# A change to a kernel

A Trainium2 kernel in raw Bass. Each change is traced through the code before it is run; then its result is given, and at the end why.

## The inputs

From the reference program:

~~~python
kernel_name = 'mk_lm_tower_d1_tok_ids512_r4_a87ce0'
~~~

The reference program's inputs, by name, type and shape:

~~~text
x: int32 [16, 128]
L0_tok_emb_2: float32 [25000, 128]
L0_tok_emb_3: float32 [25000, 128]
L0_tok_emb_4: float32 [25000, 128]
L0_tok_proj_w: float32 [128, 384]
L0_tok_proj_b: float32 [128]
L0_attn_Wq: float32 [128, 128]
L0_attn_bq: float32 [128]
L0_attn_Wk: float32 [128, 128]
L0_attn_bk: float32 [128]
L0_attn_Wv: float32 [128, 128]
L0_attn_bv: float32 [128]
L0_attn_Wo: float32 [128, 128]
L0_attn_bo: float32 [128]
L0_ffn_gate_weight: float32 [1, 128, 8]
L0_ffn_experts: float32 [8, 128, 128]
~~~

## The kernel

This version passes the check below. Parts that the changes do not touch are left out, as marked.

~~~python
from contextlib import ExitStack
import concourse.bass as bass
from concourse import mybir
F32 = mybir.dt.float32
BF16 = mybir.dt.bfloat16
F16 = mybir.dt.float16
I32 = mybir.dt.int32
U32 = mybir.dt.uint32
ALU = mybir.AluOpType
ACT = mybir.ActivationFunctionType
AX = mybir.AxisListType
P = 128
T, S, D = 16, 128, 128
H = 8
HD = D // H
NG = 3
VOCAB = 25000
E = 8
CAP = S // E
SUPER = 4
TPS = 4
SPT = P // T
SPS = SPT * TPS
SINKHORN_ITERS = 8
LN_EPS = 1e-5
GATE_EPS = 1e-6
ROUND = float(3 * 2 ** 22)
# ... lines 28 to 41 stand in the diff
C_SIN = C_COS + T
C_ALL_OF_ROW = C_SIN + T
# ... lines 44 to 47 left out
class Chain:
    def __init__(self, eng, sem, per=0):
        self.eng, self.sem, self.per, self.n = eng, sem, per, 0
    def begin(self):
        self.n = 0
    def step(self, ins, k=0):
        self.n += 1
        ins.then_inc(self.sem, 1)
        self.eng.wait_ge(self.sem, k * self.per + self.n)
def wait_freed(eng, sem, count):
    if not (isinstance(count, int) and count == 0):
        eng.wait_ge(sem, count)
def lm_layer(nc, x_win, emb_2, emb_3, emb_4, weights, experts, bias_rows, consts, rope, pick, edge, out):
    with ExitStack() as ctx:
        def sb(name, shape, dt=F32):
            return ctx.enter_context(nc.sbuf_tensor(name, shape, dt))
        def sem(name):
            return ctx.enter_context(nc.semaphore(name))
        def halves(name, shape):
            return [sb(name + "_hi", shape, F16), sb(name + "_lo", shape, F16)]
        w_sb = sb("w_sb", [P, W_ALL])
        c_sb = sb("c_sb", [P, C_ALL])
        rope_h = sb("rope_h", [P, 2, T, 32], F16)
        pick_sb = sb("pick_sb", [P, 2, T * SPS], F16)
        edge_sb = sb("edge_sb", [P, NG, T])
        mean_of = sb("mean_of", [P, P], F16)
        later_bf = sb("later_bf", [P, P], BF16)
# ... lines 75 to 90 stand in the diff
        xnT = halves("xnT", [P, SPS, T])
        wq_rot = halves("wq_rot", [P, T, D])
        wk_rot = halves("wk_rot", [P, T, D])
        b_rot = sb("b_rot", [P, 2, T])
        b_rotT = halves("b_rotT", [P, D])
        QT = sb("QT", [P, 2, SPS, T], F16)
        KT = halves("KT", [P, SPS, T])
# ... lines 98 to 106 left out
        h2 = sb("h2", [P, TPS, D])
        x2 = sb("x2", [P, TPS, D])
        x2T = halves("x2T", [P, T, S])
        stats = [sb(f"stats{n}", [P, TPS, 6]) for n in range(2)]
        mean = [sb(f"mean{n}", [P, TPS]) for n in range(2)]
        mdiff = [sb(f"mdiff{n}", [P, TPS]) for n in range(2)]
        var_eps = [sb(f"var_eps{n}", [P, TPS]) for n in range(2)]
        lnv = [sb(f"lnv{n}", [P, TPS]) for n in range(2)]
# ... lines 115 to 120 stand in the diff
        KA = sb("KA", [P, P])
        KAT = sb("KAT", [P, P])
# ... lines 123 to 141 left out
        onehotT = sb("onehotT", [P, T, S], F16)
# ... lines 143 to 146 left out
        bank = [ctx.enter_context(nc.psum_tensor(f"bank{n}", [P, 512], F32)) for n in range(8)]
        PV, HX, QB, KB, VB, SB, PB = (0, 1), 2, 3, 4, 5, 6, 7
        EMBT = (*PV, QB, KB)
        h2_dram = nc.dram_tensor("h2_scratch", (S * T, D), F32, kind="Internal").ap()
        x2_dram = nc.dram_tensor("x2_scratch", (S * T, D), F32, kind="Internal").ap()
        ident = c_sb[:, C_IDENT:C_IDENT + P]
        group = c_sb[:, C_GROUP:C_GROUP + 8]
# ... lines 154 to 161 stand in the diff
        w_hi, w_lo = sem("w_hi"), sem("w_lo")
# ... lines 163 to 176 stand in the diff
        scores_done, shifted, probs_ready = sem("scores_done"), sem("shifted"), sem("probs_ready")
# ... lines 178 to 185 stand in the diff
            sem(n) for n in ("logits_done", "ka_ready", "kaT_done", "kb_ready"))
        r_ready, colsum_done, c_ready, rowsum_done, sink_step = (
            sem(n) for n in ("r_ready", "colsum_done", "c_ready", "rowsum_done", "sink_step"))
        scaled_ready, rowsumB_done, top_step, m_ready, later_done = (
            sem(n) for n in ("scaled_ready", "rowsumB_done", "top_step", "m_ready", "later_done"))
        slot_ready, wg_ready, slotT_done, onehot_ready = (
            sem(n) for n in ("slot_ready", "wg_ready", "slotT_done", "onehot_ready"))
        xg_done, xg_hi, xg_lo, ohT_done, ohT_copied = (
            sem(n) for n in ("xg_done", "xg_hi", "xg_lo", "ohT_done", "ohT_copied"))
        yT_done, yT_copied, y_done, y_hi, y_lo, scat_done, res_ready = (
# ... lines 196 to 211 stand in the diff
            sp.dma_start(exp_sb[:, :, :], experts).then_inc(exp_in, 16)
            with sp.Fori(0, SUPER) as k:
                rows = bass.ds(k * (TPS * P), TPS * P)
# ... lines 215 to 220 stand in the diff
            sp.wait_ge(h2_stored, 16 * SUPER)
            sp.dma_start(h2s[:, :, :], h2_dram.rearrange("(s t) d -> s t d", t=T)).then_inc(h2s_in, 16)
            for c in range(NCH):
                sp.wait_ge(res_ready, c + 1)
                sp.dma_start(out[c * CHUNK:(c + 1) * CHUNK, :, :].rearrange("b s d -> s b d"),
                             res[:, c * CHUNK:(c + 1) * CHUNK, :]).then_inc(out_stored, 16)
            sp.wait_ge(out_stored, 16 * NCH)
        @block.gpsimd
        def _(pool):
            tables = (emb_2, emb_3, emb_4)
            def gather(k):
                for i in range(TPS):
                    if k > 0:
                        pool.wait_ge(embT_done, TPS * (k - 1) + i + 1)
# ... lines 235 to 238 left out
                    for n in range(NG):
# ... lines 240 to 243 left out
                            bass.IndirectOffsetOnAxis(ap=idx_all[:, tile, n:n + 1], axis=0),
                            bounds_check=VOCAB - 1, oob_is_err=False).then_inc(gathered[i], 16)
# ... lines 246 to 252 stand in the diff
            gather(0)
            pool.wait_ge(brow_in, 16)
# ... lines 255 to 263 left out
        def _(act):
            def guess_rstd(n, k):
                act.wait_ge(var_ready[n], k + 1)
# ... lines 267 to 283 stand in the diff
                act.activation(xnT[0][:, :, :], bank[HX][:, :].rearrange("p (s t) -> p s t", t=T),
                               ACT.Copy).then_inc(xnT_hi, 1)
            def take_q(k):
                act.wait_ge(q_done, k + 1)
                wait_freed(act, qx_v, k)
                act.activation(QT[:, 0, :, :].rearrange("p s t -> p t s"), bank[QB][:, :].rearrange("p (t s) -> p t s", t=T),
                               ACT.Copy).then_inc(q_hi, 1)
            def take_k(k):
                act.wait_ge(k_done, k + 1)
                wait_freed(act, scores_done, k)
                act.activation(KT[0][:, :, :].rearrange("p s t -> p t s"), bank[KB][:, :].rearrange("p (t s) -> p t s", t=T),
                               ACT.Copy).then_inc(k_hi, 1)
# ... lines 296 to 300 left out
            def take_v(k):
                act.wait_ge(v_done, k + 1)
                wait_freed(act, pv_done, k)
                act.activation(V1[0][:, :, :, 0:HD], bank[VB][:, :].rearrange("p (i g d) -> p i g d", i=TPS, d=HD),
                               ACT.Copy).then_inc(v_hi, 1)
            def exps(k):
                act.wait_ge(shifted, k + 1)
                act.activation(prob[:, :, :], prob[:, :, :], ACT.Exp, scale=1 / UP ** 2).then_inc(probs_ready, 1)
            def take_p(k):
                act.wait_ge(PT_done, k + 1)
                wait_freed(act, px_v, k)
                act.activation(PT[:, 0, :, :], bank[PB][:, :].rearrange("p (a t) -> p a t", t=T), ACT.Copy).then_inc(PT_hi, 1)
# ... lines 313 to 317 left out
            def copy_attnT(k):
                act.wait_ge(attnT_done, k + 1)
                act.activation(attnT[0][:, :, :], bank[SB][:, :].rearrange("p (i d) -> p i d", d=D),
                               ACT.Copy).then_inc(attnT_hi, 1)
            def copy_x2T(k):
                act.wait_ge(x2T_done, k + 1)
                dst = x2T[0][:, :, k * SPS:(k + 1) * SPS] if isinstance(k, int) else x2T[0][:, :, bass.ds(k * SPS, SPS)]
                act.activation(dst.rearrange("p t s -> p s t"), bank[VB][:, :].rearrange("p (s t) -> p s t", t=T),
# ... lines 326 to 357 stand in the diff
                take_p(k)
                if before:
                    copy_x2T(k - 1)
                mask_p(k)
                if a_next:
                    take_q(k + 1)
                    take_k(k + 1)
                    mask_q(k + 1)
# ... lines 366 to 378 stand in the diff
            act.wait_ge(exp_in, 16)
            act.activation(exp_h[0][:, :, :], exp_sb[:, :, :], ACT.Copy, scale=UP).then_inc(exp_hi, 1)
# ... lines 381 to 384 left out
            act.activation(x2s_h[0][:, :, :], x2s[:, :, :], ACT.Copy).then_inc(x2s_hi, 1)
            for step in range(NCH + 2):
                if step < NCH:
                    c = step
                    act.wait_ge(xg_done, c + 1)
                    if c >= 2:
# ... lines 391 to 396 stand in the diff
                    act.activation(yT[:, c % 2, :, :, :].rearrange("p b e j -> p e b j"),
                                   bank[3][:, :].rearrange("p (e b j) -> p e b j", b=CHUNK, e=E), ACT.Copy).then_inc(yT_copied, 1)
                if 2 <= step:
                    c = step - 2
# ... lines 401 to 407 stand in the diff
            def product(dst, w, x, start=True, stop=True):
# ... lines 409 to 418 stand in the diff
                rows, w0 = slice(32 * j, 32 * j + 32), (W_Q, W_K)[n]
                product(bank[4 + j][:, :], [w_h[part][rows, w0:w0 + D] for part in range(2)],
                        [rope_h[rows, part, :, :] for part in range(2)]).then_inc(rope_mm, 1)
            def turn(k, i):
                pe.wait_ge(gathered[i], (k + 1) * (16 * NG))
                if i < 2:
                    if not isinstance(k, int) or k > 1:
                        pe.wait_ge(attn_ready, k - 1)
                else:
                    wait_freed(pe, (q_lo, k_lo)[i - 2], k)
# ... lines 429 to 448 stand in the diff
            def rotated(n, b, w, done):
                for part in range(2):
                    pe.matmul(bank[b][:, :], b_rotT[part][:, :], pick_sb[:, n, :], start=(part == 0), stop=False)
                for t in range(T):
                    ins = product(bank[b][:, t * SPS:(t + 1) * SPS], [w[part][:, t, :] for part in range(2)],
                                  [xnT[part][:, :, t] for part in range(2)], start=False, stop=(t == T - 1))
                ins.then_inc(done, 1)
            def query_key(k):
                pe.wait_ge(xnT_hi, k + 1)
                pe.wait_ge(xnT_lo, k + 1)
                rotated(0, QB, wq_rot, q_done)
                rotated(1, KB, wk_rot, k_done)
            def value(k):
                wait_freed(pe, v_lo, k)
# ... lines 463 to 469 stand in the diff
                                  [w_h[part][:, W_V:W_V + D] for part in range(2)], start=False, stop=(i == TPS - 1))
                ins.then_inc(v_done, 1)
            def scores(k):
# ... lines 473 to 476 left out
                for s in range(SPS):
                    ins = product(bank[SB][:, s * T:(s + 1) * T],
                                  [Qx[:, part, s, :, :].rearrange("p g t -> p (g t)") for part in range(2)],
                                  [KT[part][:, s, :] for part in range(2)])
# ... lines 481 to 486 stand in the diff
                else:
                    pe.wait_ge(v_lo, k + 2)
                for i in range(TPS):
                    ins = pe.transpose(bank[VB][:, i * D:(i + 1) * D], x2[:, i, :], ident)
                ins.then_inc(x2T_done, 1)
            def transpose_prob(k):
                pe.wait_ge(probs_ready, k + 1)
                wait_freed(pe, h2_ready, k)
# ... lines 495 to 514 left out
            def project_out(k):
                pe.wait_ge(attnT_hi, k + 1)
                pe.wait_ge(attnT_lo, k + 1)
                for i in range(TPS):
                    ins = product(bank[PB][:, i * D:(i + 1) * D], [attnT[part][:, i, :] for part in range(2)],
                                  [w_h[part][:, W_O:W_O + D] for part in range(2)])
# ... lines 521 to 552 stand in the diff
                transpose_prob(k)
                if before:
                    transpose_x2(k - 1)
                if a_next:
                    query_key(k + 1)
                weigh_v(k)
                if a_next:
                    value(k + 1)
                transpose_attn(k)
                if emb_next:
                    for i in range(TPS):
# ... lines 564 to 571 stand in the diff
            with pe.Fori(1, SUPER - 2) as k:
                supertile(k, True, True, True)
# ... lines 574 to 576 left out
            pe.wait_ge(x2T_hi, SUPER)
            pe.wait_ge(x2T_lo, SUPER)
# ... lines 579 to 583 left out
            pe.transpose(bank[1][:, 0:P], KA[:, :], ident).then_inc(kaT_done, 1)
# ... lines 585 to 597 left out
            pe.transpose(bank[5][:, 0:P], slot[:, :], ident).then_inc(slotT_done, 1)
            pe.wait_ge(wg_ready, 1)
            pe.transpose(bank[6][:, 0:P], wgate[:, :], ident).then_inc(slotT_done, 1)
# ... lines 601 to 606 left out
            def gather(c):
# ... lines 608 to 618 left out
                if c >= 2:
                    pe.wait_ge(ohT_copied, c - 1)
# ... lines 621 to 623 left out
                ins.then_inc(ohT_done, 1)
            def apply_experts(c):
# ... lines 626 to 629 left out
                w = CHUNK * CAP
                for e in range(E):
                    ins = product(bank[3][:, e * w:(e + 1) * w], [exp_h[part][:, e, :] for part in range(2)],
                                  [xg[part][:, c % 2, e, :, :] for part in range(2)])
# ... lines 634 to 643 stand in the diff
                pe.wait_ge(y_hi, c + 1)
                pe.wait_ge(y_lo, c + 1)
                pe.wait_ge(ohT_copied, c + 1)
                if c >= 1:
                    pe.wait_ge(res_ready, c)
                for b in range(CHUNK):
                    for part in range(2):
                        ins = pe.matmul(bank[5][:, b * D:(b + 1) * D], onehotT[:, c * CHUNK + b, :],
                                        y[part][:, c % 2, b, :], start=(part == 0), stop=(part == 1))
                ins.then_inc(scat_done, 1)
            for step in range(NCH + 3):
                if step < NCH:
# ... lines 656 to 665 stand in the diff
            def mod_vocab(v):
                ids.step(dve.tensor_scalar(quot[:, :], v, 1.0 / VOCAB, 0.5 / VOCAB - 0.5, ALU.mult, ALU.add))
                ids.step(dve.tensor_scalar(quot[:, :], quot[:, :], ROUND, -ROUND, ALU.add, ALU.add))
                ids.step(dve.scalar_tensor_tensor(v, quot[:, :], -float(VOCAB), v, ALU.mult, ALU.add))
            def emit(n):
                dve.tensor_tensor(idx_all[:, :, n], gram[:, n, :], edge_sb[:, n, :], ALU.add).then_inc(idx_ready, 1)
            def shift_in(dst, prev, byte):
                ids.step(dve.scalar_tensor_tensor(dst, prev, 64.0, byte, ALU.mult, ALU.add))
            dve.wait_ge(x_in, 32)
# ... lines 675 to 687 left out
            setup.step(dve.memset(mean_of[:, :], 1.0 / P))
            for part, value in ((0, 1.0), (1, 0.0)):
                setup.step(dve.memset(V1[part][:, :, :, HD:HD + 1], value))
# ... lines 691 to 701 stand in the diff
                setup.step(dve.tensor_scalar(b_rot[:, n, :], c_sb[:, C_COS:C_COS + T],
                                             w_sb[:, W_BIAS + n:W_BIAS + n + 1], scale, ALU.mult, ALU.mult))
                setup.step(dve.tensor_scalar(rden[:, n, :], c_sb[:, C_SIN:C_SIN + T],
                                             w_sb[:, W_BIAS + 2 + n:W_BIAS + 3 + n], scale, ALU.mult, ALU.mult))
                ins = dve.tensor_tensor(b_rot[:, n, :], b_rot[:, n, :], rden[:, n, :], ALU.add)
            ins.then_inc(setup_done, 1)
            def ln_stats(n, k, src):
# ... lines 709 to 711 left out
            def ln_variance(n, k):
# ... lines 713 to 724 left out
                dve.tensor_tensor(var_eps[n][:, :], var_eps[n][:, :], mdiff[n][:, :], ALU.add).then_inc(var_ready[n], 1)
            def ln_refine(n, k):
                dve.wait_ge(rstd0_ready[n], k + 1)
                dve.scalar_tensor_tensor(nwt[n][:, :], rstd0[n][:, :], -0.5, rstd0[n][:, :], ALU.mult, ALU.mult)\
                    .then_inc(ln_step[n], 1)
                dve.wait_ge(ln_step[n], k * LN_STEPS + 4)
                dve.tensor_tensor(nwt[n][:, :], nwt[n][:, :], var_eps[n][:, :], ALU.mult).then_inc(ln_step[n], 1)
                dve.wait_ge(ln_step[n], k * LN_STEPS + 5)
                dve.scalar_tensor_tensor(rstd[n][:, :], nwt[n][:, :], 1.5, rstd0[n][:, :], ALU.add, ALU.mult)\
# ... lines 734 to 740 stand in the diff
            LN_STEPS = 6
# ... lines 742 to 751 stand in the diff
            def take_xnT(k):
                low(xnT[1][:, :, :], bank[HX][:, :].rearrange("p (s t) -> p s t", t=T), xnT[0][:, :, :], xnT_hi, k + 1, xnT_lo)
            def take_q(k):
                wait_freed(dve, qx_a, k)
                low(QT[:, 1, :, :].rearrange("p s t -> p t s"), bank[QB][:, :].rearrange("p (t s) -> p t s", t=T),
# ... lines 757 to 770 left out
            def shift(k):
                dve.wait_ge(scores_done, k + 1)
                sc = bank[SB][:, :].rearrange("p (s t) -> p s t", t=T)
                dve.tensor_reduce(smax[:, :], sc, AX.X, ALU.max).then_inc(max_done, 1)
                dve.wait_ge(max_done, k + 1)
                dve.tensor_tensor(prob[:, :, :], sc, smax[:, :].unsqueeze(2).to_broadcast([P, SPS, T]),
                                  ALU.subtract).then_inc(shifted, 1)
# ... lines 778 to 786 left out
            def normalise(k):
                dve.wait_ge(pv_done, k + 1)
                o = [bank[PV[n]][:, 0:2 * H * (HD + 1)].rearrange("p (a d) -> p a d", d=HD + 1) for n in range(2)]
                for n in range(2):
                    ins = dve.reciprocal(rden[:, n, :], o[n][:, :, HD])
                ins.then_inc(rden_done, 1)
                dve.wait_ge(rden_done, k + 1)
                for n in range(2):
                    ins = dve.tensor_tensor(attn[:, 2 * n:2 * n + 2, :].rearrange("p i (g d) -> p (i g) d", d=HD),
                                            o[n][:, :, 0:HD], rden[:, n, :].unsqueeze(2).to_broadcast([P, 2 * H, HD]),
                                            ALU.mult)
                ins.then_inc(attn_ready, 1)
# ... lines 799 to 801 left out
            def residual(k):
                dve.wait_ge(wo_done, k + 1)
                dve.wait_ge(hb_done, k + 1)
                wait_freed(dve, h2_stored, k * 16)
                wait_freed(dve, x2_stored, k * 16)
                src = hb[:, k * TPS:(k + 1) * TPS, :] if isinstance(k, int) else hb[:, bass.ds(k * TPS, TPS), :]
                dve.scalar_tensor_tensor(h2[:, :, :], bank[PB][:, :].rearrange("p (i d) -> p i d", d=D), 1 / UP ** 2, src,
                                         ALU.mult, ALU.add).then_inc(h2_ready, 1)
                dve.wait_ge(h2_ready, k + 1)
                ln_stats(1, k, h2)
            def take_rope(n, j):
                dve.wait_ge(rope_hi, 4 * n + j + 1)
                w = (wq_rot, wk_rot)[n]
                dve.scalar_tensor_tensor(w[1][:, :, 32 * j:32 * j + 32],
# ... lines 816 to 826 stand in the diff
            stats_h(0)
            ln_variance(0, 0)
            ln_refine(0, 0)
            ln_apply(0, 0, h, xn, xn_ready)
            take_xnT(0)
            take_q(0)
# ... lines 833 to 839 stand in the diff
            ln_refine(0, 1)
            ln_apply(0, 1, h, xn, xn_ready)
            def take_x2T(k):
                cols = slice(k * SPS, (k + 1) * SPS) if isinstance(k, int) else bass.ds(k * SPS, SPS)
                low(x2T[1][:, :, cols].rearrange("p t s -> p s t"), bank[VB][:, :].rearrange("p (s t) -> p s t", t=T),
                    x2T[0][:, :, cols].rearrange("p t s -> p s t"), x2T_hi, k + 1, x2T_lo)
            def supertile(k, before, a_next, emb_next):
# ... lines 847 to 852 left out
                if a_next:
                    take_q(k + 1)
                    mask_q(k + 1, range(MASKS_V))
                normalise(k)
                if a_next:
                    take_k(k + 1)
# ... lines 859 to 878 stand in the diff
            dve.wait_ge(exp_hi, 1)
            dve.scalar_tensor_tensor(exp_h[1][:, :, :].rearrange("p e d -> p (e d)"), exp_sb[:, :, :].rearrange("p e d -> p (e d)"),
                                     UP, exp_h[0][:, :, :].rearrange("p e d -> p (e d)"), ALU.mult,
                                     ALU.subtract).then_inc(exp_lo, 1)
            dve.tensor_copy(later_bf[:, :], c_sb[:, C_LATER:C_LATER + P])
            dve.tensor_copy(ident_h[:, :], ident).then_inc(split_done, 1)
# ... lines 885 to 889 left out
            dve.tensor_scalar(KA[:, :], bank[0][:, 0:P], 1 / UP, GATE_EPS, ALU.mult, ALU.max).then_inc(ka_ready, 1)
# ... lines 891 to 894 left out
            with dve.Fori(0, SINKHORN_ITERS - 1) as n:
# ... lines 896 to 898 left out
                dve.tensor_tensor(Cj[:, :], cinv16[:, :], row_of, ALU.mult).then_inc(c_ready, 1)
# ... lines 900 to 906 left out
            dve.tensor_scalar(scaled[:, :], all_of_row, cinv[:, 0:1], None, ALU.mult).then_inc(scaled_ready, 1)
# ... lines 908 to 919 left out
            dve.tensor_tensor(slot[:, :], pos[:, :], win[:, :], ALU.mult).then_inc(slot_ready, 1)
            dve.scalar_tensor_tensor(wgate[:, :], G[:, :], 1 / UP, win[:, :], ALU.mult, ALU.mult).then_inc(wg_ready, 1)
            dve.wait_ge(slotT_done, 1)
            tk.step(dve.tensor_copy(slotT[:, :], bank[5][:, 0:P]))
            def one_hot(c):
                n = CHUNK * E
                dve.tensor_tensor(onehot[:, c * CHUNK:(c + 1) * CHUNK, :, :].rearrange("p b e j -> p (b e) j"),
                                  slotT[:, c * n:(c + 1) * n].unsqueeze(2).to_broadcast([P, n, CAP]),
                                  slot_no.unsqueeze(1).to_broadcast([P, n, CAP]), ALU.is_equal).then_inc(onehot_ready, 1)
            one_hot(0)
            dve.wait_ge(slotT_done, 2)
            dve.tensor_reduce(gate_tok[:, :], bank[6][:, 0:P].rearrange("p (b e) -> p b e", e=E), AX.X,
                              ALU.add).then_inc(gate_ready, 1)
            for step in range(NCH + 3):
                if step + 1 < NCH:
                    one_hot(step + 1)
                if step < NCH:
                    c = step
                    dve.wait_ge(xg_done, c + 1)
                    if c >= 2:
# ... lines 940 to 952 stand in the diff
                    dve.wait_ge(scat_done, c + 1)
                    if c == 0:
                        dve.wait_ge(gate_ready, 1)
                        dve.wait_ge(h2s_in, 16)
                    for b in range(CHUNK):
                        row = c * CHUNK + b
# ... lines 959 to 961 left out
def _constants():
# ... lines 963 to 971 left out
    half = HD // 2
# ... lines 973 to 979 left out
    rope = np.zeros((P, T, 32), np.float32)
# ... lines 981 to 990 left out
    rope = np.stack([rope_hi, (rope - rope_hi).astype(np.float16)], 1)
# ... lines 992 to 1001 left out
    return c, rope, pick, edge
def kernel(x, L0_tok_emb_2, L0_tok_emb_3, L0_tok_emb_4, L0_tok_proj_w, L0_tok_proj_b, L0_attn_Wq, L0_attn_bq,
           L0_attn_Wk, L0_attn_bk, L0_attn_Wv, L0_attn_bv, L0_attn_Wo, L0_attn_bo, L0_ffn_gate_weight, L0_ffn_experts):
    import numpy as np
    import concourse.bacc as bacc
    from concourse.bass_utils import run_bass_kernel_spmd
    def swap_halves(b):
# ... lines 1009 to 1017 stand in the diff
    x_win = np.stack([padded[:, j:j + S].reshape(T, T, SPT).transpose(2, 0, 1).reshape(P, T) for j in range(WINDOW)], 1)
    arrays = {
# ... lines 1020 to 1026 stand in the diff
    nc = bacc.Bacc("TRN2", target_bir_lowering=False, num_devices=1)
    args = [nc.dram_tensor(n, a.shape, mybir.dt.from_np(a.dtype), kind="ExternalInput").ap() for n, a in arrays.items()]
# ... lines 1029 to 1031 left out
~~~

## The check

Each version is built for the chip and then run in the instruction-level simulator with its race detector on. The run must end, and the outputs must be finite and agree with the reference within bounds. A version can fail by a data race, a semaphore race, a deadlock, NaN or inf, wrong values, a read of memory that it has not written, or a refusal by the build. The simulator fills memory that was never written with NaN and refuses most reads of bytes that still belong to an earlier tile.

## Change 1, to the kernel above

~~~diff
--- before.py
+++ after.py
@@ -28,14 +28,15 @@
 NO_ROW = float(2 ** 20)
 UP = 64.0
 WINDOW = 4
-W_PROJ = 0
-W_V = W_PROJ + NG * D
+W_V = 0
 W_O = W_V + D
 W_Q = W_O + D
 W_K = W_Q + D
 W_GATE = W_K + D
-W_BIAS = W_GATE + E
-W_ALL = W_BIAS + 4
+W_SPLIT = W_GATE + E
+W_BIAS = W_SPLIT
+W_PROJ = W_BIAS + 5
+W_ALL = W_PROJ + NG * D
 C_IDENT = 0
 C_GROUP = C_IDENT + P
 C_COS = C_GROUP + 8
@@ -75,16 +76,17 @@
         ident_h = sb("ident_h", [P, P], F16)
         exp_sb = sb("exp_sb", [P, E, D])
         exp_h = halves("exp", [P, E, D])
-        brow = sb("brow", [P, 3, D])
-        brow_h = halves("brow2", [P, 3, D])
-        w_h = halves("w", [P, W_BIAS])
+        brow = sb("brow", [P, 2, D])
+        bv_h = halves("bv", [P, D])
+        w_h = halves("w", [P, W_SPLIT])
         xi = sb("xi", [P, WINDOW, T], I32)
         xf = sb("xf", [P, WINDOW, T])
         gram = sb("gram", [P, NG, T])
         quot = sb("quot", [P, T])
         idx_all = sb("idx_all", [P, T, NG], U32)
         emb = sb("emb", [P, TPS, NG, D])
-        embT = halves("embT", [P, TPS, NG * D])
+        embT = sb("embT", [P, TPS, NG * D])
+        hT = sb("hT", [P, TPS, P])
         h = sb("h", [P, TPS, D])
         hb = sb("hb", [P, T, D])
         xn = sb("xn", [P, TPS, D])
@@ -115,6 +117,7 @@
         rstd0 = [sb(f"rstd0{n}", [P, TPS]) for n in range(2)]
         nwt = [sb(f"nwt{n}", [P, TPS]) for n in range(2)]
         rstd = [sb(f"rstd{n}", [P, TPS]) for n in range(2)]
+        shift_by = [sb(f"shift_by{n}", [P, TPS]) for n in range(2)]
         x2s = sb("x2s", [P, T, D])
         x2s_h = halves("x2s2", [P, T, D])
         h2s = sb("h2s", [P, T, D])
@@ -154,8 +157,8 @@
         row_of = c_sb[:, C_ROW_OF:C_ROW_OF + T]
         all_of_row = c_sb[:, C_ALL_OF_ROW:C_ALL_OF_ROW + P]
         slot_no = c_sb[:, C_SLOT:C_SLOT + CAP]
-        x_in, c_in, w_in, rope_in, exp_in, brow_in, pick_in = (
-            sem(n) for n in ("x_in", "c_in", "w_in", "rope_in", "exp_in", "brow_in", "pick_in"))
+        x_in, c_in, w_in, proj_in, rope_in, exp_in, brow_in, pick_in = (
+            sem(n) for n in ("x_in", "c_in", "w_in", "proj_in", "rope_in", "exp_in", "brow_in", "pick_in"))
         ids_step, idx_ready = sem("ids_step"), sem("idx_ready")
         emb_cleared, pick_cleared = sem("emb_cleared"), sem("pick_cleared")
         gathered = [sem(f"gathered{n}") for n in range(TPS)]
@@ -163,14 +166,17 @@
         rope_mm, rope_hi, rope_lo, setup_step, setup_done, brotT_done, brotT_hi, brotT_lo = (
             sem(n) for n in ("rope_mm", "rope_hi", "rope_lo", "setup_step", "setup_done", "brotT_done", "brotT_hi",
                              "brotT_lo"))
-        embT_done, embT_hi, embT_lo, proj_done = (sem(n) for n in ("embT_done", "embT_hi", "embT_lo", "proj_done"))
+        embT_done, embT_copied, hT_done, hT_copied, h_done = (
+            sem(n) for n in ("embT_done", "embT_copied", "hT_done", "hT_copied", "h_done"))
         ln_step = [sem("ln1_step"), sem("ln2_step")]
         max_done, rden_done = sem("max_done"), sem("rden_done")
         h_ready, hb_done = sem("h_ready"), sem("hb_done")
         var_ready = [sem("var1_ready"), sem("var2_ready")]
         ln_log = [sem("ln1_log"), sem("ln2_log")]
         rstd0_ready = [sem("rstd1_guess"), sem("rstd2_guess")]
-        xn_ready, xnT_done, xnT_hi, xnT_lo = (sem(n) for n in ("xn_ready", "xnT_done", "xnT_hi", "xnT_lo"))
+        shift_ready = [sem("ln1_shift"), sem("ln2_shift")]
+        xn_ready, xn_ready_a, xnT_done, xnT_hi, xnT_lo = (
+            sem(n) for n in ("xn_ready", "xn_ready_a", "xnT_done", "xnT_hi", "xnT_lo"))
         q_done, k_done, v_done = sem("q_done"), sem("k_done"), sem("v_done")
         q_hi, k_hi, v_hi, q_lo, k_lo, v_lo = (sem(n) for n in ("q_hi", "k_hi", "v_hi", "q_lo", "k_lo", "v_lo"))
         qx_v, qx_a = sem("qx_v"), sem("qx_a")
@@ -178,8 +184,8 @@
         PT_done, PT_hi, PT_lo, px_v, px_a = (sem(n) for n in ("PT_done", "PT_hi", "PT_lo", "px_v", "px_a"))
         pv_done, attn_ready, attnT_done, attnT_hi, attnT_lo = (
             sem(n) for n in ("pv_done", "attn_ready", "attnT_done", "attnT_hi", "attnT_lo"))
-        wo_done, h2_ready, x2_ready, x2T_done, x2T_hi, x2T_lo = (
-            sem(n) for n in ("wo_done", "h2_ready", "x2_ready", "x2T_done", "x2T_hi", "x2T_lo"))
+        wo_done, h2_ready, x2_ready, x2_ready_a, x2T_done, x2T_hi, x2T_lo = (
+            sem(n) for n in ("wo_done", "h2_ready", "x2_ready", "x2_ready_a", "x2T_done", "x2T_hi", "x2T_lo"))
         h2_stored, x2_stored, h2s_in, x2s_in = (sem(n) for n in ("h2_stored", "x2_stored", "h2s_in", "x2s_in"))
         x2s_hi, x2s_lo, exp_hi, exp_lo = (sem(n) for n in ("x2s_hi", "x2s_lo", "exp_hi", "exp_lo"))
         logits_done, ka_ready, kaT_done, kb_ready = (
@@ -196,16 +202,19 @@
             sem(n) for n in ("yT_done", "yT_copied", "y_done", "y_hi", "y_lo", "scat_done", "res_ready"))
         gate_ready, split_done, out_stored = sem("gate_ready"), sem("split_done"), sem("out_stored")
         MASKS_V = 6
+        LN_TILES_V = 2
         CHUNK = 4
         NCH = T // CHUNK
+        Y_BANK = (4, 2)
         block = ctx.enter_context(nc.Block())
         @block.sync
         def _(sp):
             sp.dma_start(xi[:, :, :], x_win).then_inc(x_in, 16)
             sp.dma_start(edge_sb[:, :, :], edge).then_inc(x_in, 16)
-            sp.dma_start(w_sb[:, :], weights).then_inc(w_in, 16)
+            sp.dma_start(w_sb[:, 0:W_PROJ], weights[:, 0:W_PROJ]).then_inc(w_in, 16)
             sp.dma_start(rope_h[:, :, :, :], rope).then_inc(rope_in, 16)
             sp.dma_start(c_sb[:, :], consts).then_inc(c_in, 16)
+            sp.dma_start(w_sb[:, W_PROJ:W_ALL], weights[:, W_PROJ:W_ALL]).then_inc(proj_in, 16)
             sp.dma_start(brow[:, :, :], bias_rows.partition_broadcast(P)).then_inc(brow_in, 16)
             sp.wait_ge(pick_cleared, 1)
             sp.dma_start(pick_sb[0:2 * T, :, :], pick.rearrange("p n t s -> p n (t s)")).then_inc(pick_in, 16)
@@ -215,6 +224,7 @@
                 sp.wait_ge(h2_ready, k + 1)
                 sp.dma_start(h2_dram[rows, :].rearrange("(i p) d -> p i d", p=P), h2[:, :, :]).then_inc(h2_stored, 16)
                 sp.wait_ge(x2_ready, k + 1)
+                sp.wait_ge(x2_ready_a, k + 1)
                 sp.dma_start(x2_dram[rows, :].rearrange("(i p) d -> p i d", p=P), x2[:, :, :]).then_inc(x2_stored, 16)
             sp.wait_ge(x2_stored, 16 * SUPER)
             sp.dma_start(x2s[:, :, :], x2_dram.rearrange("(s t) d -> s t d", t=T)).then_inc(x2s_in, 16)
@@ -246,7 +256,7 @@
             def add_bo(k):
                 pool.wait_ge(h_ready, k + 1)
                 pool.tensor_tensor(hb[:, k * TPS:(k + 1) * TPS, :], h[:, :, :],
-                                   brow[:, 2:3, :].to_broadcast([P, TPS, D]), ALU.add).then_inc(hb_done, 1)
+                                   brow[:, 1:2, :].to_broadcast([P, TPS, D]), ALU.add).then_inc(hb_done, 1)
             pool.memset(emb[:, 0, :, :], 0.0).then_inc(emb_cleared, 1)
             pool.wait_ge(emb_cleared, 1)
             pool.memset(pick_sb[:, :, :], 0.0).then_inc(pick_cleared, 1)
@@ -267,17 +277,32 @@
                 act.activation(lnv[n][:, :], var_eps[n][:, :], ACT.Ln).then_inc(ln_log[n], 1)
                 act.wait_ge(ln_log[n], k + 1)
                 act.activation(rstd0[n][:, :], lnv[n][:, :], ACT.Exp, scale=-0.5).then_inc(rstd0_ready[n], 1)
-            def embed(k, tiles):
-                for i in tiles:
+            def embed(k):
+                for i in range(TPS):
                     act.wait_ge(embT_done, k * TPS + i + 1)
                     if not (isinstance(k, int) and k == 0):
-                        act.wait_ge(proj_done, (k - 1) * TPS + i + 1)
-                    act.activation(embT[0][:, i, :], bank[EMBT[i]][:, 0:NG * D], ACT.Copy).then_inc(embT_hi, 1)
+                        act.wait_ge(hT_done, (k - 1) * 2 + i // 2 + 1)
+                    act.activation(embT[:, i, :], bank[EMBT[i]][:, 0:NG * D], ACT.Copy).then_inc(embT_copied, 1)
+                for half in range(2):
+                    act.wait_ge(hT_done, 2 * k + half + 1)
+                    act.activation(hT[:, 2 * half:2 * half + 2, :],
+                                   bank[HX][:, 2 * half * P:(2 * half + 2) * P].rearrange("p (i c) -> p i c", i=2),
+                                   ACT.Identity, bias=w_sb[:, W_BIAS + 4:W_BIAS + 5]).then_inc(hT_copied, 1)
             def copy_h(k):
-                act.wait_ge(proj_done, TPS * (k + 1))
+                act.wait_ge(h_done, k + 1)
                 wait_freed(act, hb_done, k)
-                act.activation(h[:, :, :], bank[HX][:, :].rearrange("p (i d) -> p i d", d=D), ACT.Copy,
-                               scale=1 / UP).then_inc(h_ready, 1)
+                act.activation(h[:, :, :], bank[HX][:, :].rearrange("p (i d) -> p i d", d=D), ACT.Copy).then_inc(h_ready, 1)
+            def normalise(n, k, src, dst, ready):
+                act.wait_ge(shift_ready[n], k + 1)
+                for i in range(LN_TILES_V, TPS):
+                    ins = act.activation(dst[:, i, :], src[:, i, :], ACT.Identity, bias=shift_by[n][:, i:i + 1],
+                                         scale=rstd[n][:, i:i + 1])
+                ins.then_inc(ready, 1)
+            def normalise_h(k):
+                normalise(0, k, h, xn, xn_ready_a)
+            def normalise_h2(k):
+                wait_freed(act, x2_stored, k * 16)
+                normalise(1, k, h2, x2, x2_ready_a)
             def copy_xnT(k):
                 act.wait_ge(xnT_done, k + 1)
                 wait_freed(act, v_done, k)
@@ -326,32 +351,33 @@
                                ACT.Copy).then_inc(x2T_hi, 1)
             act.preload_act_table_set("natural_log_exp_and_others")
             act.wait_ge(w_in, 16)
-            act.activation(w_h[0][:, :], w_sb[:, 0:W_BIAS], ACT.Copy, scale=UP).then_inc(w_hi, 1)
+            act.activation(w_h[0][:, :], w_sb[:, 0:W_SPLIT], ACT.Copy, scale=UP).then_inc(w_hi, 1)
             act.wait_ge(brow_in, 16)
-            act.activation(brow_h[0][:, :, :], brow[:, :, :], ACT.Copy, scale=UP).then_inc(w_hi, 1)
+            act.activation(bv_h[0][:, :], brow[:, 0, :], ACT.Copy, scale=UP).then_inc(w_hi, 1)
             def take_rope(n, j):
                 act.wait_ge(rope_mm, 4 * n + j + 1)
                 act.activation((wq_rot, wk_rot)[n][0][:, :, 32 * j:32 * j + 32],
                                bank[4 + j][:, :].rearrange("p (t c) -> p t c", c=32), ACT.Copy,
                                scale=HD ** -0.5 if n == 0 else 1.0).then_inc(rope_hi, 1)
-            for j in range(4):
-                take_rope(0, j)
-            for i in range(TPS):
-                take_rope(1, i)
-                embed(0, [i])
+            for n in range(2):
+                for j in range(4):
+                    take_rope(n, j)
             act.wait_ge(brotT_done, 1)
             act.activation(b_rotT[0][0:2 * T, :], bank[VB][0:2 * T, 0:D], ACT.Copy).then_inc(brotT_hi, 1)
+            embed(0)
             copy_h(0)
             guess_rstd(0, 0)
+            normalise_h(0)
             copy_xnT(0)
             take_q(0)
             take_k(0)
             mask_q(0)
             take_v(0)
-            embed(1, range(TPS))
+            embed(1)
             copy_h(1)
             exps(0)
             guess_rstd(0, 1)
+            normalise_h(1)
             def supertile(k, before, a_next, emb_next):
                 if a_next:
                     copy_xnT(k + 1)
@@ -366,13 +392,17 @@
                     take_v(k + 1)
                 copy_attnT(k)
                 if emb_next:
-                    embed(k + 2, range(TPS))
-                    copy_h(k + 2)
+                    embed(k + 2)
                 guess_rstd(1, k)
                 if emb_next:
+                    copy_h(k + 2)
+                normalise_h2(k)
+                if emb_next:
                     guess_rstd(0, k + 2)
                 if a_next:
                     exps(k + 1)
+                if emb_next:
+                    normalise_h(k + 2)
             supertile(0, False, True, True)
             with act.Fori(1, SUPER - 2) as k:
                 supertile(k, True, True, True)
@@ -391,6 +421,10 @@
                         act.wait_ge(yT_done, c - 1)
                     act.activation(xg[0][:, c % 2, :, :, :].rearrange("p e b j -> p b e j"),
                                    bank[0][:, :].rearrange("p (b e j) -> p b e j", b=CHUNK, e=E), ACT.Copy).then_inc(xg_hi, 1)
+                    act.wait_ge(ohT_done, c + 1)
+                    act.activation(onehotT[:, c * CHUNK:(c + 1) * CHUNK, :],
+                                   bank[6 + c % 2][:, 0:256].bitcast(F16).rearrange("p (b s) -> p b s", b=CHUNK),
+                                   ACT.Copy).then_inc(ohT_copied, 1)
                 if 1 <= step <= NCH:
                     c = step - 1
                     act.wait_ge(yT_done, c + 1)
@@ -401,7 +435,7 @@
                     act.wait_ge(y_done, c + 1)
                     if c >= 2:
                         act.wait_ge(scat_done, c - 1)
-                    act.activation(y[0][:, c % 2, :, :], bank[4][:, :].rearrange("p (b d) -> p b d", b=CHUNK),
+                    act.activation(y[0][:, c % 2, :, :], bank[Y_BANK[c % 2]][:, :].rearrange("p (b d) -> p b d", b=CHUNK),
                                    ACT.Copy).then_inc(y_hi, 1)
         @block.tensor
         def _(pe):
@@ -409,10 +443,6 @@
                 pe.matmul(dst, w[0], x[0], start=start, stop=False)
                 pe.matmul(dst, w[0], x[1], start=False, stop=False)
                 return pe.matmul(dst, w[1], x[0], start=False, stop=stop)
-            def bias(dst, n):
-                for part in range(2):
-                    pe.matmul(dst, mean_of[:, :], brow_h[part][:, n:n + 1, :].to_broadcast([P, TPS, D]),
-                              start=(part == 0), stop=False)
             def rope(n, j):
                 if n == 1:
                     pe.wait_ge(rope_lo, j + 1)
@@ -429,20 +459,25 @@
                 for n in range(NG):
                     ins = pe.transpose(bank[EMBT[i]][:, n * D:(n + 1) * D], emb[:, i, n, :], ident)
                 ins.then_inc(embT_done, 1)
-            def project(k, i):
-                if i == 0:
-                    wait_freed(pe, xnT_lo, k)
-                    bias(bank[HX][:, :], 0)
-                pe.wait_ge(embT_hi, k * TPS + i + 1)
-                pe.wait_ge(embT_lo, k * TPS + i + 1)
-                for n in range(NG):
-                    ins = product(bank[HX][:, i * D:(i + 1) * D],
-                                  [embT[part][:, i, n * D:(n + 1) * D] for part in range(2)],
-                                  [w_h[part][:, W_PROJ + n * D:W_PROJ + (n + 1) * D] for part in range(2)],
-                                  start=False, stop=(i == TPS - 1 and n == NG - 1))
-                ins.then_inc(proj_done, 1)
+            def project(k):
+                wait_freed(pe, xnT_lo, k)
+                for half in range(2):
+                    tiles = slice(2 * half, 2 * half + 2)
+                    pe.wait_ge(embT_copied, k * TPS + 2 * half + 2)
+                    for n in range(NG):
+                        ins = pe.matmul(bank[HX][:, 2 * half * P:(2 * half + 2) * P],
+                                        w_sb[:, W_PROJ + n * D:W_PROJ + (n + 1) * D], embT[:, tiles, n * D:(n + 1) * D],
+                                        start=(n == 0), stop=(n == NG - 1))
+                    ins.then_inc(hT_done, 1)
+            def transpose_h(k):
+                for half in range(2):
+                    pe.wait_ge(hT_copied, 2 * k + half + 1)
+                    for i in range(2 * half, 2 * half + 2):
+                        ins = pe.transpose(bank[HX][:, i * P:(i + 1) * P], hT[:, i, :], ident)
+                ins.then_inc(h_done, 1)
             def transpose_xn(k):
                 pe.wait_ge(xn_ready, k + 1)
+                pe.wait_ge(xn_ready_a, k + 1)
                 for i in range(TPS):
                     ins = pe.transpose(bank[HX][:, i * D:(i + 1) * D], xn[:, i, :], ident)
                 ins.then_inc(xnT_done, 1)
@@ -463,7 +498,9 @@
                 if not isinstance(k, int) or k > 1:
                     pe.wait_ge(x2T_hi, k - 1)
                     pe.wait_ge(x2T_lo, k - 1)
-                bias(bank[VB][:, :], 1)
+                for part in range(2):
+                    pe.matmul(bank[VB][:, :], mean_of[:, :], bv_h[part][:, :].unsqueeze(1).to_broadcast([P, TPS, D]),
+                              start=(part == 0), stop=False)
                 for i in range(TPS):
                     ins = product(bank[VB][:, i * D:(i + 1) * D],
                                   [xnT[part][:, i * SPT:(i + 1) * SPT, :].rearrange("p s t -> p (s t)") for part in range(2)],
@@ -481,6 +518,7 @@
                 ins.then_inc(scores_done, 1)
             def transpose_x2(k):
                 pe.wait_ge(x2_ready, k + 1)
+                pe.wait_ge(x2_ready_a, k + 1)
                 if isinstance(k, int) and k == SUPER - 1:
                     pe.wait_ge(x2T_hi, k)
                     pe.wait_ge(x2T_lo, k)
@@ -521,32 +559,30 @@
                 ins.then_inc(wo_done, 1)
             pe.wait_ge(w_lo, 1)
             pe.wait_ge(rope_in, 16)
-            for j in range(4):
-                rope(0, j)
+            for n in range(2):
+                for j in range(4):
+                    rope(n, j)
             pe.wait_ge(c_in, 16)
-            pe.wait_ge(w_lo, 2)
-            for i in range(TPS):
-                rope(1, i)
-                if i == TPS - 1:
-                    pe.wait_ge(rope_lo, 5)
-                turn(0, i)
-                if i > 0:
-                    project(0, i - 1)
             pe.wait_ge(setup_done, 1)
             pe.wait_ge(rope_lo, 6)
             pe.transpose(bank[VB][0:2 * T, 0:D], b_rot[:, :, :].rearrange("p n t -> p (n t)"), ident).then_inc(brotT_done, 1)
-            project(0, TPS - 1)
+            for i in range(TPS):
+                turn(0, i)
+            pe.wait_ge(proj_in, 16)
+            project(0)
+            transpose_h(0)
             transpose_xn(0)
             pe.wait_ge(rope_lo, 8)
             pe.wait_ge(brotT_lo, 1)
+            pe.wait_ge(w_lo, 2)
             pe.wait_ge(pick_in, 16)
             query_key(0)
             value(0)
             for i in range(TPS):
                 turn(1, i)
             scores(0)
-            for i in range(TPS):
-                project(1, i)
+            project(1)
+            transpose_h(1)
             def supertile(k, before, a_next, emb_next):
                 if a_next:
                     transpose_xn(k + 1)
@@ -564,8 +600,8 @@
                         turn(k + 2, i)
                 project_out(k)
                 if emb_next:
-                    for i in range(TPS):
-                        project(k + 2, i)
+                    project(k + 2)
+                    transpose_h(k + 2)
                 if a_next:
                     scores(k + 1)
             supertile(0, False, True, True)
@@ -634,10 +670,10 @@
                 ins.then_inc(yT_done, 1)
             def turn_y(c):
                 pe.wait_ge(yT_copied, c + 1)
-                if c >= 1:
-                    pe.wait_ge(y_lo, c)
+                if c >= 2:
+                    pe.wait_ge(y_lo, c - 1)
                 for b in range(CHUNK):
-                    ins = pe.transpose(bank[4][:, b * P:(b + 1) * P],
+                    ins = pe.transpose(bank[Y_BANK[c % 2]][:, b * P:(b + 1) * P],
                                        yT[:, c % 2, b, :, :].rearrange("p e j -> p (e j)"), ident)
                 ins.then_inc(y_done, 1)
             def scatter(c):
@@ -656,10 +692,10 @@
                     gather(step)
                 if 1 <= step <= NCH:
                     apply_experts(step - 1)
+                if 2 <= step <= NCH + 1:
+                    turn_y(step - 2)
                 if 3 <= step:
                     scatter(step - 3)
-                if 2 <= step <= NCH + 1:
-                    turn_y(step - 2)
         @block.vector
         def _(dve):
             ids = Chain(dve, ids_step)
@@ -691,11 +727,11 @@
                 setup.step(dve.memset(b_rotT[part][:, :], 0.0))
             dve.wait_ge(w_in, 16)
             dve.wait_ge(w_hi, 1)
-            dve.scalar_tensor_tensor(w_h[1][:, :], w_sb[:, 0:W_BIAS], UP, w_h[0][:, :], ALU.mult,
+            dve.scalar_tensor_tensor(w_h[1][:, :], w_sb[:, 0:W_SPLIT], UP, w_h[0][:, :], ALU.mult,
                                      ALU.subtract).then_inc(w_lo, 1)
             dve.wait_ge(brow_in, 16)
             dve.wait_ge(w_hi, 2)
-            dve.scalar_tensor_tensor(brow_h[1][:, :, :], brow[:, :, :], UP, brow_h[0][:, :, :], ALU.mult,
+            dve.scalar_tensor_tensor(bv_h[1][:, :], brow[:, 0, :], UP, bv_h[0][:, :], ALU.mult,
                                      ALU.subtract).then_inc(w_lo, 1)
             dve.wait_ge(c_in, 16)
             for n, scale in ((0, UP * HD ** -0.5), (1, UP)):
@@ -734,7 +770,9 @@
                     .then_inc(ln_step[n], 1)
             def ln_apply(n, k, src, dst, ready):
                 dve.wait_ge(ln_step[n], k * LN_STEPS + 6)
-                for i in range(TPS):
+                dve.scalar_tensor_tensor(shift_by[n][:, :], mean[n][:, :], -1.0, rstd[n][:, :], ALU.mult, ALU.mult)\
+                    .then_inc(shift_ready[n], 1)
+                for i in range(LN_TILES_V):
                     ins = dve.tensor_scalar(dst[:, i, :], src[:, i, :], mean[n][:, i:i + 1], rstd[n][:, i:i + 1],
                                             ALU.subtract, ALU.mult)
                 ins.then_inc(ready, 1)
@@ -742,10 +780,6 @@
             def low(dst, src, hi, hi_ready, count, ready):
                 dve.wait_ge(hi_ready, count)
                 dve.tensor_tensor(dst, src, hi, ALU.subtract).then_inc(ready, 1)
-            def embed(k, tiles):
-                for i in tiles:
-                    low(embT[1][:, i, :], bank[EMBT[i]][:, 0:NG * D], embT[0][:, i, :], embT_hi,
-                        k * TPS + i + 1, embT_lo)
             def stats_h(k):
                 dve.wait_ge(h_ready, k + 1)
                 ln_stats(0, k, h)
@@ -816,11 +850,9 @@
                                          bank[4 + j][:, :].rearrange("p (t c) -> p t c", c=32),
                                          HD ** -0.5 if n == 0 else 1.0,
                                          w[0][:, :, 32 * j:32 * j + 32], ALU.mult, ALU.subtract).then_inc(rope_lo, 1)
-            for j in range(4):
-                take_rope(0, j)
-            for i in range(TPS):
-                take_rope(1, i)
-                embed(0, [i])
+            for n in range(2):
+                for j in range(4):
+                    take_rope(n, j)
             dve.wait_ge(brotT_hi, 1)
             dve.tensor_tensor(b_rotT[1][0:2 * T, :], bank[VB][0:2 * T, 0:D], b_rotT[0][0:2 * T, :],
                               ALU.subtract).then_inc(brotT_lo, 1)
@@ -833,7 +865,6 @@
             mask_q(0, range(MASKS_V))
             take_k(0)
             take_v(0)
-            embed(1, range(TPS))
             shift(0)
             stats_h(1)
             ln_variance(0, 1)
@@ -859,20 +890,18 @@
                 take_attnT(k)
                 if a_next:
                     take_v(k + 1)
-                if emb_next:
-                    embed(k + 2, range(TPS))
                 residual(k)
                 ln_variance(1, k)
+                ln_refine(1, k)
+                ln_apply(1, k, h2, x2, x2_ready)
                 if emb_next:
                     stats_h(k + 2)
                     ln_variance(0, k + 2)
-                ln_refine(1, k)
+                if a_next:
+                    shift(k + 1)
                 if emb_next:
                     ln_refine(0, k + 2)
                     ln_apply(0, k + 2, h, xn, xn_ready)
-                if a_next:
-                    shift(k + 1)
-                ln_apply(1, k, h2, x2, x2_ready)
             supertile(0, False, True, True)
             with dve.Fori(1, SUPER - 2) as k:
                 supertile(k, True, True, True)
@@ -940,13 +969,9 @@
                         dve.wait_ge(yT_done, c - 1)
                     dve.tensor_copy(xg[1][:, c % 2, :, :, :].rearrange("p e b j -> p b e j"),
                                     bank[1][:, :].rearrange("p (b e j) -> p b e j", b=CHUNK, e=E)).then_inc(xg_lo, 1)
-                    dve.wait_ge(ohT_done, c + 1)
-                    dve.tensor_copy(onehotT[:, c * CHUNK:(c + 1) * CHUNK, :],
-                                    bank[6 + c % 2][:, 0:256].bitcast(F16).rearrange("p (b s) -> p b s", b=CHUNK))\
-                        .then_inc(ohT_copied, 1)
                 if 2 <= step <= NCH + 1:
                     c = step - 2
-                    low(y[1][:, c % 2, :, :], bank[4][:, :].rearrange("p (b d) -> p b d", b=CHUNK),
+                    low(y[1][:, c % 2, :, :], bank[Y_BANK[c % 2]][:, :].rearrange("p (b d) -> p b d", b=CHUNK),
                         y[0][:, c % 2, :, :], y_hi, c + 1, y_lo)
                 if 3 <= step:
                     c = step - 3
@@ -1009,9 +1034,11 @@
         return np.asarray(b).reshape(H, 2, HD // 2)[:, ::-1].reshape(D)
     proj = np.asarray(L0_tok_proj_w).reshape(D, NG, D).transpose(2, 1, 0).reshape(D, NG * D)
     weights = np.concatenate([
-        proj, np.asarray(L0_attn_Wv).T, np.asarray(L0_attn_Wo).T, np.asarray(L0_attn_Wq), np.asarray(L0_attn_Wk),
+        np.asarray(L0_attn_Wv).T, np.asarray(L0_attn_Wo).T, np.asarray(L0_attn_Wq), np.asarray(L0_attn_Wk),
         np.asarray(L0_ffn_gate_weight)[0],
-        np.stack([np.asarray(L0_attn_bq), np.asarray(L0_attn_bk), swap_halves(L0_attn_bq), swap_halves(L0_attn_bk)], 1),
+        np.stack([np.asarray(L0_attn_bq), np.asarray(L0_attn_bk), swap_halves(L0_attn_bq), swap_halves(L0_attn_bk),
+                  np.asarray(L0_tok_proj_b)], 1),
+        proj,
     ], axis=1)
     consts, rope, pick, edge = _constants()
     padded = np.pad(np.asarray(x), ((0, 0), (2, 1)))
@@ -1020,7 +1047,7 @@
         "x_win": x_win, "emb_2": np.asarray(L0_tok_emb_2), "emb_3": np.asarray(L0_tok_emb_3),
         "emb_4": np.asarray(L0_tok_emb_4), "weights": weights,
         "experts": np.asarray(L0_ffn_experts).transpose(1, 0, 2),
-        "bias_rows": np.stack([np.asarray(L0_tok_proj_b), np.asarray(L0_attn_bv), np.asarray(L0_attn_bo)]),
+        "bias_rows": np.stack([np.asarray(L0_attn_bv), np.asarray(L0_attn_bo)]),
         "consts": consts, "rope": rope, "pick": pick, "edge": edge,
     }
     arrays = {n: np.ascontiguousarray(a) for n, a in arrays.items()}
~~~

### Trace

1. The hunks in order:
   - The weight layout moves W_PROJ last, and W_SPLIT bounds w_h. A bias column is added at W_BIAS+4.
   - brow shrinks to two rows and bv_h replaces brow_h. embT becomes one fp32 buffer; hT and shift_by are new.
   - New semaphores: proj_in, embT_copied, hT_done, hT_copied, h_done, shift_ready, xn_ready_a, x2_ready_a.
   - sp splits the w_sb load and adds a wait before the x2 store. add_bo uses row 1.
   - ACT: embed(k) also copies hT from bank HX in halves, and normalise takes layer-norm tiles 2 and 3. The prologue and supertile are reordered. The onehotT copy moves to ACT, and the y copy uses Y_BANK.
   - PE: project works in halves into HX, and transpose_h writes back into HX. bias() is inlined in value. The prologue is reordered. turn_y uses banks 4 and 2 and precedes scatter.
   - DVE: embed and the onehotT copy are removed, ln_apply takes two tiles, and the order changes.
   - The host arrays follow the new layout.

2. Do layout and host agree? The host order is Wv, Wo, Wq, Wk, gate, five bias columns, proj, matching W_V=0 through W_PROJ=W_BIAS+5. The rows are bv, bo, so `brow[:, 0, :]` is bv and `brow[:, 1:2, :]` is bo. They agree.

3. Is every new buffer written before its first read? The bias column sits below W_PROJ, so the `w_in` load carries it, and ACT waits `w_in`. The proj columns come with `proj_in`, and PE waits on that before `project(0)`. w_h covers 0:W_SPLIT, which includes the gate. bv_h needs w_lo 2, waited before value(0). These reads are covered.

4. Values. hT = w_proj.T @ embT gives feature rows by token columns. Identity with `bias=w_sb[:, W_BIAS + 4:W_BIAS + 5]` adds one value per feature partition. transpose_h returns token rows. UP no longer scales this path, and copy_h drops `scale=1 / UP` with it. On ACT, x*rstd + (-mean*rstd) equals DVE's (x-mean)*rstd. The values match.

5. Does the new prologue free its banks? rope(n,j) uses banks 4 to 7. PE waits rope_lo 6 before the b_rot transpose into bank 5 and before turn(0,3) into bank 4, whose last rope read is rope_lo 5. turn(0,2) writes bank 3, which rope does not use. rope_lo 8 is waited before banks 6 and 7 are reused. The removed `rope_lo, 5` wait is subsumed by 6.

6. embT and hT reuse. embed(1) tile i waits hT_done (1-1)*2 + i//2 + 1, which is 1,1,2,2: project(0)'s halves have read those tiles. For k=2 the values are 3,3,4,4. hT is rewritten in embed(k) after copy_h(k-1), which waited h_done k, so the transposes are over. EMBT banks are rewritten by turn(1,i) only after project(0) saw embT_copied 4. These close.

7. rstd, shift_by and the split outputs. For n=1, residual(k+1) waits x2_stored (k+1)*16, and that store waited x2_ready_a, so ACT has finished with h2, rstd and shift_by. For n=0, xnT_done follows xn_ready_a, and DVE meets it through xnT_hi in take_xnT. ACT's write of x2 for k comes after copy_x2T(k-1), which waited x2T_done, and after its own x2_stored wait. Ordered.

8. Is there a cycle in the supertile? ACT embed(k+2) needs hT_done, hence PE project(k+2) after project_out(k). That needs attnT, which ACT copied earlier. guess_rstd(1,k) then needs DVE's residual, which needs wo_done, already issued. DVE ln_refine(1,k) needs that guess. ACT copy_h(k+2) needs h_done; normalise_h2 needs shift_ready[1], which DVE gives before stats_h(k+2). shift(k+1) needs scores, issued after transpose_h(k+2). exps precedes normalise_h, as shift precedes ln_refine(0). No cycle appears in the printed lines.

9. Expert tail. turn_y(0) goes to bank 4, turn_y(1) to bank 2, and turn_y(2) waits y_lo 1, which frees bank 4. y[c%2] is held by scat_done c-1. onehotT is copied by ACT after ohT_done c+1, from alternating banks 6 and 7. The swapped PE order makes no cycle: turn_y(2) needs y_lo 1, and scatter(1) is not needed for it. Earlier users of bank 2 in the gate code are left out.

10. Can two engines meet in bank HX? project(0) half 0 writes HX columns 0:256, then `ins.then_inc(hT_done, 1)`. Half 1 waits `embT_copied` 4. ACT copies all four embT tiles first and only then waits hT_done 1, so embT_copied 4 has already been raised before ACT begins its half-0 read. PE is therefore free to run its three fp32 matmuls into HX columns 256:512 while ACT's `act.activation(hT[:, 2 * half:2 * half + 2, :]` reads HX columns 0:256. Neither waits for the other: PE's next wait on ACT is hT_copied in transpose_h, after both halves.

11. A second meeting: transpose_h half 0 waits hT_copied 2k+1 and writes HX columns 0:256. At that point ACT goes on to half 1, reading HX columns 256:512 once hT_done 2 is in. Again nothing orders these two.

12. Do disjoint columns save this? The bytes are disjoint, but HX is a 512-column fp32 tensor, one 2 KiB bank, over all 128 partitions. The Trainium skill (PSUM) says that a TensorE write and a ScalarE read of the same bank and quadrant at once raise PSUM_COLLISION even at disjoint columns. The old code avoided this: copy_h waited `proj_done, TPS * (k + 1)`, when all writes were done.

13. Data bits in HX: half 1's `start=(n == 0)` clears written-bits of the bank, but half 0's group has finished, so values are unhurt.

14. Weighing. Layout, semaphores and values close on the printed lines. The remaining fault is the unordered PE write against ACT read within bank HX, present from the first project(0) and repeated each supertile. If the detector works by bank, this is met first. If it compares only bytes, the version likely runs through. The forecast is a bank conflict in HX, with real doubt about the detector's granularity.

Verdict before the run: it fails with a data race (chance of passing: 46 in 100).

### Result

The version failed with a data race.

~~~text
PsumBankConflict: PSUM bank conflict (core 0): Activation READ(bank2) and the earlier PE WRITE(bank2) both use PSUM bank 2, partitions 0-31, and nothing orders them: the earlier instruction is PE instruction #43 and engine Activation is only synchronized with PE instructions through #40.
Prior Instruction I-637 :  PE Matmult out=[dt.float32@bank2_set+256:[[512, 128], [1, 256]]] in=[dt.float32@embT_set+1024:[[1536, 128], [384, 2], [1, 128]], dt.float32@w_sb_set+781:[[909, 128], [1, 128]]] start_tensor_calc=False stop_tensor_calc=True tile_size=(128, 128) tile_position=(0, 0)  update:S[hT_done]++1
Current Instruction I-306 : ACT Activation wait:S[hT_done]>=1 out=[dt.float32@hT_set:[[512, 128], [1, 256]]] in=[dt.float32@bank2_set:[[512, 128], [1, 256]], dt.float32@w_sb_set+524:[[909, 128], [1, 1]], 1, 0] func=ActivationFunctionType.Identity  update:S[hT_copied]++1
~~~

## Trying a fix

Step 10 found this: ACT's I-306 waits `hT_done` 1 and reads bank2, while PE's I-637 writes bank2_set+256, the half that raises count 2. Step 11's reverse meeting needs mending too: `transpose_h` must wait for both `hT_copied` counts before it writes HX.

~~~diff
--- before.py
+++ after.py
@@ -285,5 +285,5 @@
                     act.activation(embT[:, i, :], bank[EMBT[i]][:, 0:NG * D], ACT.Copy).then_inc(embT_copied, 1)
                 for half in range(2):
-                    act.wait_ge(hT_done, 2 * k + half + 1)
+                    act.wait_ge(hT_done, 2 * k + 2)
                     act.activation(hT[:, 2 * half:2 * half + 2, :],
                                    bank[HX][:, 2 * half * P:(2 * half + 2) * P].rearrange("p (i c) -> p i c", i=2),
@@ -472,5 +472,5 @@
             def transpose_h(k):
                 for half in range(2):
-                    pe.wait_ge(hT_copied, 2 * k + half + 1)
+                    pe.wait_ge(hT_copied, 2 * k + 2)
                     for i in range(2 * half, 2 * half + 2):
                         ins = pe.transpose(bank[HX][:, i * P:(i + 1) * P], hT[:, i, :], ident)
~~~

ACT now reads HX only after both halves are projected, and PE transposes into HX only after both copies. `project` waits on no `hT_copied`, and both copies precede ACT's wait for `h_done`, so the stronger waits close no cycle. All increments and totals stay as they were. What remains is a fault that the early stop hid, in the split layer norm or in bank 2's new use by `turn_y`; most of that order closes on the printed lines. Chance of passing: 80 in 100.

The patched version passed the check.

The run confirms that the patched order passes in the simulator; it was not run on a chip. The patch cures the fault, and gives up the overlap between the halves of HX; the half-wise matmuls, copies and transposes stay. A wait for `hT_copied` before the second half of `project` would be another place for the first meeting. The hunk in `transpose_h` was not tested alone, so the run does not prove it necessary.

## Why change 1 failed

The rule is in the message and in the Trainium skill's PSUM page: two engines in one bank × quadrant collide whatever the columns, with error 1004, and colliding reads mostly return wrong data. On the chip the fault shows when the accesses overlap in time; this was not run. Before the change, ACT read HX only after the last `proj_done` of the supertile, so no write of the projection was left.

The trace in hindsight. Steps 10 and 12 decided it and hold: the first gives the missing order, the second the bank rule.

Step 14's doubt, whether the detector works by bank or by bytes, is settled: it objected with columns 256:512 against 0:256.

Step 11's second meeting follows from the printed waits, but the message does not name it. The patched version closes it too, since `transpose_h` now waits for both copies.

Step 9 left bank 2's earlier gate-phase users unseen, and step 8 rested on the printed lines. The patched version keeps the expert tail and the order of calls in the supertile unchanged, and it passed in the simulator.

To carry over. When a change splits a PSUM hand-off between any two of TensorE, ScalarE and VectorE into parts of one bank, check that waits order each access of one engine against each access of the other in the same bank and quadrant, since the conflict is judged by bank and quadrant and not by columns.
